# A change to a kernel

A Trainium2 kernel in raw Bass. Each change is traced through the code before it is run; then its result is given, and at the end why.

## The inputs

The reference program's inputs, by name, type and shape:

~~~text
x: float32 [64, 64, 1024]
cond_512: float32 [64, 128]
L0_cond_weights: float32 [4, 64, 64, 3]
L0_cond_biases: float32 [4, 64]
L0_cond_mod_w: float32 [4, 64, 128]
L0_cond_mod_b: float32 [4, 64]
L0_attn_Lambda_ri: float32 [64, 2]
L0_attn_p_ri: float32 [64, 2]
L0_attn_q_ri: float32 [64, 2]
L0_attn_Vc_ri: float32 [64, 64, 2]
L0_attn_Ct_ri: float32 [1, 64, 2]
L0_attn_Bp: float32 [64, 1]
L0_attn_D: float32 [1]
L0_attn_log_step: float32 [1]
L0_cond2_weights: float32 [4, 64, 64, 3]
L0_cond2_biases: float32 [4, 64]
L0_cond2_mod_w: float32 [4, 64, 128]
L0_cond2_mod_b: float32 [4, 64]
L0_ffn_W_base: float32 [1024, 1024]
L0_ffn_b_base: float32 [1024]
L0_ffn_W_router: float32 [8, 1024]
L0_ffn_A: float32 [8, 16, 1024]
L0_ffn_B: float32 [8, 1024, 16]
~~~

## The kernel

This version passes the check below. Parts that the changes do not touch are left out, as marked.

~~~python
import itertools
from contextlib import ExitStack
import numpy as np
import concourse.bass as bass
from concourse import mybir
F32 = mybir.dt.float32
FR = mybir.dt.float32r
I32 = mybir.dt.int32
U32 = mybir.dt.uint32
ALU = mybir.AluOpType
ACT = mybir.ActivationFunctionType
AX = mybir.AxisListType
B, C, L = 64, 64, 1024
# ... lines 14 to 21 left out
KT = L // P
# ... lines 23 to 25 left out
WCOLS = L + ER + E
CHUNKS = 29
CHUNK = KT * WCOLS // CHUNKS
# ... lines 29 to 39 left out
T_IN, T_S1, T_B1, T_S3, T_B2, T_S2, T_B3, T_S4, T_BETA, T_BETA4, T_C0, T_C1, NTAB = range(13)
# ... lines 41 to 43 left out
CHUNK_TURN = 3
LOW, HIGH = slice(0, C), slice(C, P)
HALF = (LOW, HIGH)
ALL = slice(0, P)
# ... lines 48 to 71 left out
def layouts(v):
# ... lines 73 to 101 left out
    a["x1w"] = x1.reshape(P, 2 * 2 * C)
# ... lines 103 to 123 left out
def build(nc, d, out):
    with ExitStack() as ctx:
# ... lines 126 to 130 left out
        sh.psum = [ctx.enter_context(nc.psum_tensor(f"psum{i}", [P, 2, 512], F32)) for i in range(4)]
# ... lines 132 to 141 left out
        sh.x1w = sb("x1w", [P, 2, 2, C])
# ... lines 143 to 146 left out
        sh.tabs = sb("tabs", [P, 2, NTAB, B])
# ... lines 148 to 189 left out
def edge_pairs():
    return ((LOW, 0, slice(2, 7, 2), LOW, slice(0, 3)), (LOW, 1, slice(0, 5, 2), LOW, slice(1, 4)),
            (LOW, 0, slice(3, 6, 2), HIGH, slice(0, 2)), (LOW, 1, slice(1, 6, 2), HIGH, slice(1, 4)),
            (HIGH, 0, slice(2, 7, 2), HIGH, slice(0, 3)), (HIGH, 1, slice(0, 5, 2), HIGH, slice(1, 4)),
            (HIGH, 0, slice(1, 6, 2), LOW, slice(0, 3)), (HIGH, 1, slice(1, 4, 2), LOW, slice(2, 4)))
# ... lines 195 to 200 left out
        ins = nc.gpsimd.tensor_copy(sh.xe[to, :, s, k], xg[frm, :, s, i])
# ... lines 202 to 205 left out
def edge_lay_first(nc, act, sh):
# ... lines 207 to 209 left out
    for to, s, k, frm, i in edge_pairs():
        ins = nc.scalar.activation(sh.xe[to, :, s, k], xg[frm, :, s, i], ACT.Copy)
# ... lines 212 to 215 left out
        ins = nc.tensor.matmul(bank[:, 0:EB * 10], sh.m0f[:, e // 2, q, :], sh.xe[:, :, :, 2 * q:2 * q + 5],
                               start=q == 0, stop=q == 1)
# ... lines 218 to 221 left out
        ins = nc.tensor.matmul(bank[:, 0:EB * 8], sh.em1[:, e // 2, q, :], sh.ae[:, :, :, q:q + 4], start=q == 0, stop=q == 1)
# ... lines 223 to 226 left out
        ins = nc.tensor.matmul(bank[LOW, 0:EB * 12], sh.em2[:, e // 2, q, :],
                               view(flat4(sh.de), q, (18, EB), (11, 2), (1, 6)), start=q == 0, stop=q == 1)
# ... lines 229 to 232 left out
        ins = nc.tensor.matmul(bank[LOW, 0:EB * 4], sh.em3[:, e // 2, q, :], sh.ee[:, :, :, q:q + 2], start=q == 0, stop=q == 2)
    ins.then_inc(sh.pe_edge, 1)
def edge_link(ve, sh, ins, read=None):
# ... lines 236 to 240 left out
def edge_tab(sh, e, i, n, rows=ALL):
    g = EB * (e % 2)
    return sh.tabs[rows, e // 2, i, g:g + EB].unsqueeze(2).unsqueeze(3).to_broadcast([rows.stop - rows.start, EB, 2, n])
def edge_scale(nc, ve, sh, e, src):
# ... lines 245 to 247 left out
    nc.vector.tensor_tensor(sh.xg[:, :, :], src, sh.tabs[:, e // 2, T_IN, g:g + EB].unsqueeze(2).to_broadcast([P, EB, 8]),
                            ALU.mult).then_inc(sh.edge_scaled, 1)
    nc.vector.tensor_scalar(sh.apadf[:, :, :], sh.tabs[:, e // 2, T_B1, g:g + EB].unsqueeze(2).to_broadcast([P, EB, 4]),
                            -1.0, None, ALU.mult)
def edge_ve0(nc, ve, sh, e, bank):
    V, c, g = nc.vector, e // 2, EB * (e % 2)
# ... lines 254 to 266 left out
def edge_double_first(nc, act, sh, bank):
    act.wait_ge(sh.edge_first, 1)
    for half, shift in ((LOW, 0), (HIGH, 1)):
        for src, odd in ((LOW, 0), (HIGH, 1)):
            o = shift + odd
            ins = nc.scalar.activation(sh.de[half, :, :, o:o + 7:2],
                                       bank[src, 0:EB * 8].rearrange("p (b s n) -> p b s n", s=2, n=4), ACT.Copy)
    ins.then_inc(sh.edge_up, 1)
def edge_ve1(nc, ve, sh, e, bank):
    V = nc.vector
# ... lines 277 to 282 left out
    edge_link(ve, sh, V.tensor_tensor(et, prod, edge_tab(sh, e, T_S2, 4), ALU.mult), (e, 1))
    edge_link(ve, sh, V.tensor_tensor(et, et, edge_tab(sh, e, T_B2, 4), ALU.add))
    g = EB * (e % 2)
    ins = V.tensor_tensor(corner, corner, sh.tabs[:, e // 2, T_C0:T_C0 + 2, g:g + EB].rearrange("p s b -> p b s"), ALU.add)
# ... lines 287 to 296 left out
    V = nc.vector
# ... lines 298 to 302 left out
        ins = V.tensor_tensor(view(flat4(sh.ee), 1, (8, EB), (3, 2), (1, 3), rows=half), et[:, :, :, odd:6:2],
                              edge_tab(sh, e, T_B3, 3, LOW), ALU.add)
    ins.then_inc(sh.edge_mid, 1)
def edge_ve3(nc, ve, sh, e, bank):
    V, c, g = nc.vector, e // 2, EB * (e % 2)
# ... lines 308 to 312 left out
        ins = V.tensor_scalar(sh.vfix[half, c, g:g + EB, :], et[:, :, :, odd], sh.vec[LOW, 1, c, 3:4], None, ALU.add)
    ins.then_inc(sh.vfix_ready, 1)
def program(nc, d, out, sb, sem, sh):
    psum, ident, m0f, m0_h, m0_l, cm_h, cm_l, w3T = sh.psum, sh.ident, sh.m0f, sh.m0_h, sh.m0_l, sh.cm_h, sh.cm_l, sh.w3T
    tabs, iota8, vec = sh.tabs, sh.iota8, sh.vec
    r_h, r_l, x1w = sh.r_h, sh.r_l, sh.x1w
# ... lines 319 to 322 left out
    wst = sb("wst", [P, CHUNK])
# ... lines 324 to 327 left out
    vbuf = sb("vbuf", [P, 2 * H + 2 * Q])
# ... lines 329 to 342 left out
    y1_h = sb("y1_h", [P, 2, 2, C], FR)
# ... lines 344 to 351 left out
    s_odd = xo[:, 0:3 * P].rearrange("p (j b c) -> p j b c", j=3, b=2)
# ... lines 353 to 416 left out
    wt_h = sb("wt_h", [P, KT * WCOLS], FR)
# ... lines 418 to 426 left out
    mid_ready, beta_ready, pe_beta, beta_tab = sem("mid_ready"), sem("beta_ready"), sem("pe_beta"), sem("beta_tab")
# ... lines 428 to 442 left out
    wst_in, w_hi, w_lo = sem("wst_in"), sem("w_hi"), sem("w_lo")
# ... lines 444 to 447 left out
    y1_hi, y1_lo, step1_done, c1_hi, c1_lo = sem("y1_hi"), sem("y1_lo"), sem("step1_done"), sem("c1_hi"), sem("c1_lo")
    step2_done, blur = sem("step2_done"), sem("blur")
    pair_done, pair_out, third_done, third_out = sem("pair_done"), sem("pair_out"), sem("third_done"), sem("third_out")
    v3_odd, v3_val, v3_fix, tr_done = sem("v3_odd"), sem("v3_val"), sem("v3_fix"), sem("tr_done")
    in_scaled = sem("in_scaled")
    u_hi, u_lo = sem("u_hi"), sem("u_lo")
    odd_out, sum_ready, s_hi, s_lo = sem("odd_out"), sem("sum_ready"), sem("s_hi"), sem("s_lo")
# ... lines 455 to 463 left out
    ps_x, ps_y = psum[2], psum[3]
# ... lines 465 to 471 left out
    def at(g, n=1, i=0):
        return n * g + i + 1
    def here(*tiles_):
        return all(0 <= g <= LAST for g in tiles_)
    def place(g):
        return g // TILES, g % TILES
    def one(t):
        return slice(t, t + 1)
    def batch(t, b):
        return slice(2 * t + b, 2 * t + b + 1)
    def batches(t):
        return slice(2 * t, 2 * t + 2)
# ... lines 484 to 488 left out
    def turn_is(i, *which):
        return i in which
# ... lines 491 to 521 left out
    def by_blocks(g):
        return here(g) and TILES < g < LAST
    def first(g):
        return here(g) and place(g)[0] == 0
    def second(g):
        return here(g) and place(g)[0] == 1
    def chunk(i):
        return 0 <= i - CHUNK_TURN < CHUNKS
# ... lines 530 to 539 left out
    with nc.Block() as block:
        @block.sync
        def _(sp):
            def loads():
# ... lines 544 to 547 left out
                sp.dma_start(x1w[:, :, :, :].rearrange("p c n o -> p (c n o)"), d["x1w"]).then_inc(x1w_in, 16)
# ... lines 549 to 567 left out
            def body(i):
                if first(i - 2):
# ... lines 570 to 574 left out
                if second(i - 2):
                    _, t = place(i - 2)
                    row = P * t
                    if turn_is(i - 2, LAST):
# ... lines 579 to 581 left out
                    else:
                        if turn_is(i - 2, LAST - 1):
# ... lines 584 to 587 left out
                if here(i + 2) and not turn_is(i, -2):
# ... lines 589 to 592 left out
                if first(i - 1):
# ... lines 594 to 597 left out
                if second(i - 1):
# ... lines 599 to 606 left out
                if turn_is(i, 0):
                    to_dram()
                if here(i + 1):
                    sp.wait_ge(blur, at(i + 1))
                    if not here(i):
                        sp.wait_ge(pads_ready, 1)
                    if here(i):
# ... lines 614 to 618 left out
                if turn_is(i, -1):
                    later_loads()
                if turn_is(i, 0):
                    from_dram()
                if chunk(i):
                    n = i - CHUNK_TURN
                    if n:
                        sp.wait_ge(w_lo, n)
                    sp.dma_start(wst[:, :], d["ffn"][:, n * CHUNK:(n + 1) * CHUNK]).then_inc(wst_in, 16)
                if turn_is(i, TILES):
                    sp.wait_ge(s_lo, TILES)
                    sp.dma_start(xo[:, :], d["ffn_B"]).then_inc(bt_in, 16)
                if second(i - 1):
# ... lines 632 to 650 left out
        def _(pool):
# ... lines 652 to 724 left out
            def pair_sums(g):
                pool.wait_ge(vm_lo, at(g, 2, 1))
                G.tensor_tensor(vs_f, vm_f[:, :, :, 0, :], vm_f[:, :, :, 1, :], ALU.add).then_inc(vs_sum, 1)
# ... lines 728 to 740 left out
            def body(i):
                if here(i):
                    pair_sums_low(i)
                if first(i - 1):
                    sum_low(i - 1)
                if here(i):
                    combined(i)
                if second(i - 1):
# ... lines 749 to 755 left out
                if turn_is(i, 3):
                    squares(1)
                if turn_is(i, 4):
                    mats_low(1)
                if turn_is(i, 5):
                    tap_sums(1)
                if turn_is(i, 7):
                    r_low(1)
                if turn_is(i, -1):
# ... lines 765 to 768 left out
                    pair_sums(0)
                else:
                    if here(i + 1):
                        pair_sums(i + 1)
                        column_sums_low(i + 1)
                    if here(i + 2):
# ... lines 775 to 777 left out
        def _(act):
            A = nc.scalar.activation
# ... lines 780 to 790 left out
            def roots_of(c):
                act.wait_ge(var_ready, c + 1)
                A(dema[:, c, :, :], demt[:, c, :, :], ACT.Sqrt).then_inc(root_ready, 1)
            def mats_high(c):
                act.wait_ge(cm1_in if c else cm_in, 16)
                A(cm_h[:, c, :, :], cmf[:, c, :, :], ACT.Copy).then_inc(mats_hi, 1)
            def terms_of(tasks):
                for to, terms in tasks:
                    for w, f, place_ in terms:
                        ins = A(place_, w, ACT.Copy, scale=f)
                ins.then_inc(em_first, 1)
            def rate_times_roots():
                act.wait_ge(rate_ready, 1)
                act.wait_ge(roots_in, 16)
                A(den, roots[:, 0:2, :], ACT.Copy, scale=stp[:, 4:5]).then_inc(rate_out, 1)
            def toeplitz():
                act.wait_ge(pe_toep, 1)
                act.wait_ge(kcol_pad, 1)
                A(kcol[:, 1:L + 1].rearrange("p (a b) -> p a b", a=2), ps_toep, ACT.Copy).then_inc(kcol_ready, 1)
                act.wait_ge(kcol_ready, 1)
                for r in range(2):
                    ins = A(sh.tail_h[:, r, :, :], tail(r), ACT.Copy)
                ins.then_inc(tail_hi, 1)
                A(toep_h[:, 0, :], kcol[:, 1:L + 1:2], ACT.Copy).then_inc(toep_hi, 1)
            def toeplitz_differences():
                act.wait_ge(tdif_ready, 1)
                A(toep_h[:, 1:3, :], tdif[:, :, :], ACT.Copy).then_inc(toep_hi, 1)
            def r_high(c):
                act.wait_ge(r_sum, 2 * c + 2)
                A(r_h[:, c, :, :], r_f[:, c, :, :], ACT.Copy).then_inc(r_hi, 1)
            loads()
            act.wait_ge(zero_set, 1)
            A(warm[:, :], zero[0:1, 0:1], ACT.Sqrt)
# ... lines 824 to 830 left out
            def pairs_high():
                act.wait_ge(m0_in, 16)
                A(m0_h[:, :, :, :], m0f[:, :, :, :], ACT.Copy).then_inc(mats_hi, 1)
            def tab(c, t, b, i):
                return tabs[:, c, i, batch(t, b)]
            def scaled1(g):
                c, t = place(g)
                if t == 0:
                    act.wait_ge(mid_ready, c + 1)
                    act.wait_ge(x1w_in, 16)
                for b in range(2):
                    ins = A(y1_h[:, :, b, :], x1w[:, c, :, :], ACT.Copy, scale=tab(c, t, b, T_S2))
                ins.then_inc(y1_hi, 1)
            def composed1(g):
                c, t = place(g)
                act.wait_ge(step1_done, at(g))
                for b in range(2):
                    ins = A(c1_h[:, :, b, :], ps_taps[:, :, b, :], ACT.Copy, scale=tab(c, t, b, T_S3))
                ins.then_inc(c1_hi, 1)
            def composed2(g):
                for b in range(2):
                    act.wait_ge(vm_in[b], 32 * (g + 1))
                    if g:
                        act.wait_ge(pair_done, at(g - 1, 2, b))
                    A(vm_h[:, b, :], vm_ff[:, b, :], ACT.Copy).then_inc(vm_hi, 1)
            def column_sums(g):
                act.wait_ge(as_sum, at(g))
                A(as_h[:, :, 0:Q], a_f[:, :, :], ACT.Copy).then_inc(as_hi, 1)
            def pair_sums(g):
                act.wait_ge(vs_sum, at(g))
                A(vs_h[:, :, :, :], vs_f, ACT.Copy).then_inc(vs_hi, 1)
            def inputs(g):
                c, t = place(g)
                act.wait_ge(xin_in, 16 * (g + 1))
                for b in range(2):
                    ins = A(xin[:, b, :], xin[:, b, :], ACT.Copy, scale=tab(c, t, b, T_IN))
                ins.then_inc(in_scaled, 1)
            def inputs_high(g):
                act.wait_ge(in_scaled, at(g))
                A(xs_h[:, :, 1:H + 1], xin[:, :, :], ACT.Copy).then_inc(in_hi, 1)
            def layer0(g):
                c, t = place(g)
                for b in range(2):
                    act.wait_ge(l0_done, at(g, 2, b))
                    if b == 0 and g:
                        act.wait_ge(as_lo, at(g - 1))
                    if b == 0 and group(g) is not None:
                        act.wait_ge(sh.apad_ready, group(g) + 1)
                    A(a_f[:, b, 0:1], sh.apad_h[:, c, batch(t, b), 1].bitcast(F32), ACT.Identity,
                      bias=sh.apad_l[:, c, batch(t, b), 1].bitcast(F32))
                    A(a_f[:, b, 1:Q], ps_x[:, b, 2:H:2], ACT.Copy, scale=tab(c, t, b, T_S1)).then_inc(a_odd, 1)
                    A(by_parity(a_h, b), ps_x[:, b, :].rearrange("p (m r) -> p r m", r=2), ACT.Copy, scale=tab(c, t, b, T_S1))\
                        .then_inc(a_hi, 1)
            def pads(g):
                c, t = place(g)
                act.wait_ge(a_hi, at(g, 2, 1))
                act.wait_ge(a_lo, at(g, 2, 1))
                for to, pad in ((a_h, sh.apad_h), (a_l, sh.apad_l)):
                    whole = to[:, :, :].rearrange("p b n -> p (b n)")
                    ins = A(view(whole, 0, (APW, 2), (Q + 1, 2), (1, 2)),
                            pad[:, c, batches(t), :].rearrange("p b (s n) -> p b s n", s=2).bitcast(F32), ACT.Copy)
                ins.then_inc(a_pad, 1)
            def row_ends(g):
                c, t = place(g)
                act.wait_ge(v3_val, at(g))
                if group(g) is not None:
                    act.wait_ge(sh.vfix_ready, group(g) + 1)
                A(v3[:, :, 0:H:H - 1], sh.vfix[:, c, batches(t), :], ACT.Copy).then_inc(v3_fix, 1)
            def pair_evacuated(g, b):
                c, t = place(g)
                act.wait_ge(pair_done, at(g, 2, b))
                if b == 0 and t == 0:
                    act.wait_ge(beta_tab, c + 1)
                A(view(vbuf, H * b, (2 * H + b - H * b, 2), (2, Q)), ps_pair.rearrange("p (r m) -> p r m", r=2), ACT.Identity,
                  scale=tab(c, t, b, T_S4), bias=tab(c, t, b, T_BETA)).then_inc(pair_out, 1)
            def third_evacuated(g):
                c, t = place(g)
                act.wait_ge(third_done, at(g, 2, 1))
                for b in range(2):
                    A(v3[:, b, 1:H:2], ps_third[:, Q * b:Q * b + Q], ACT.Identity, scale=tab(c, t, b, T_S4),
                      bias=tab(c, t, b, T_BETA4)).then_inc(third_out, 1)
            def turned(g):
                act.wait_ge(tr_done, at(g))
                if by_blocks(g):
# ... lines 915 to 923 stand in the diff
                inputs(0)
                inputs_high(0)
                composed1(0)
                edge_lay_first(nc, act, sh)
                act.wait_ge(den_ready, 1)
                A(tmp, den, ACT.Square).then_inc(sq_ready, 1)
                scaled1(1)
                terms_of(fold3())
                layer0(0)
                composed1(1)
                composed2(0)
                inputs(1)
                inputs_high(1)
                column_sums(0)
                pads(0)
                pair_sums(0)
                pair_evacuated(0, 0)
                scaled1(2)
                edge_double_first(nc, act, sh, ps_p)
                pair_evacuated(0, 1)
                third_evacuated(0)
                layer0(1)
                composed2(1)
                row_ends(0)
                column_sums(1)
                pads(1)
                inputs(2)
# ... lines 951 to 970 stand in the diff
                if turn_is(i, 1):
                    toeplitz_differences()
                if here(i):
                    pair_evacuated(i, 1)
                    third_evacuated(i)
                if turn_is(i, TILES + 1):
                    act.wait_ge(s4_done, TILES)
                    act.wait_ge(bt_in, 16)
                    A(bt_h, xo[:, :], ACT.Copy, scale=LORA).then_inc(bt_hi, 1)
                if here(i + 1):
                    layer0(i + 1)
                if by_blocks(i):
                    row_ends(i)
                if here(i + 1):
                    composed2(i + 1)
                    column_sums(i + 1)
                    pads(i + 1)
                if here(i) and not by_blocks(i):
                    row_ends(i)
                if second(i - 1):
                    _, t = place(i - 1)
                    act.wait_ge(gate_step, GATE * t + 4)
                    A(gate[:, 1:2], gate[:, 0:1], ACT.Exp).then_inc(act_exp, 1)
# ... lines 994 to 1004 stand in the diff
                    mats_high(1)
                if turn_is(i, 6):
                    r_high(1)
                if style(i, -1):
                    roots_of(1)
            first_turns()
            for i in range(1, 66):
                body(i)
        @block.vector
        def _(ve):
            V = nc.vector
            steps = [0]
            def link(ins):
                steps[0] += 1
                ins.then_inc(chain, 1)
                ve.wait_ge(chain, steps[0])
            def per_channel(i, c):
                return vec[:, i, c, :].unsqueeze(2).to_broadcast([P, NL, B])
            def styles(c):
                ve.wait_ge(pe_style, c + 1)
                link(V.tensor_tensor(sty[:, c, :, :], ps_style[c][:, 0:NL * B].rearrange("p (x b) -> p x b", b=B),
                                     per_channel(0, c), ALU.add))
                V.tensor_tensor(ssq[:, c, :, :], sty[:, c, :, :], sty[:, c, :, :], ALU.mult).then_inc(ssq_ready, 1)
            def variances(c):
                ve.wait_ge(pe_demod, c + 1)
                V.tensor_scalar(demt[:, c, :, :].rearrange("p a b -> p (a b)"), ps_demod[c][:, 0:NL * B], SCALE * SCALE, EPS,
                                ALU.mult, ALU.add).then_inc(var_ready, 1)
            def inverse(c):
                ve.wait_ge(root_ready, c + 1)
                link(V.reciprocal(dem[:, c, :, :], dema[:, c, :, :]))
            def newton(c):
                d_, a_ = dem[:, c, :, :], dema[:, c, :, :]
                link(V.tensor_tensor(a_, d_, d_, ALU.mult))
                link(V.tensor_tensor(a_, a_, demt[:, c, :, :], ALU.mult))
                link(V.tensor_scalar(a_, a_, -0.5, 1.5, ALU.mult, ALU.add))
                link(V.scalar_tensor_tensor(out=d_, in0=d_, scalar=SCALE, in1=a_, op0=ALU.mult, op1=ALU.mult))
            def scales(c):
                S = [sty[:, c, l, :] for l in range(NL)]
                D = [dem[:, c, l, :] for l in range(NL)]
                T = [tabs[:, c, i, :] for i in range(NTAB)]
                V.tensor_copy(T[T_IN], S[0])
                V.tensor_tensor(T[T_S2], S[1], S[2], ALU.mult)
                V.tensor_tensor(T[T_S3], D[2], S[3], ALU.mult).then_inc(mid_ready, 1)
                V.tensor_tensor(T[T_B1], D[1], vec[:, 1, c, 0:1].to_broadcast([P, B]), ALU.mult).then_inc(beta_ready, 1)
                V.tensor_tensor(T[T_S1], D[0], D[1], ALU.mult)
                link(V.tensor_copy(T[T_S4], D[3]))
            def shifts(c):
                T = [tabs[:, c, i, :] for i in range(NTAB)]
                V.tensor_tensor(T[T_B2], sty[:, c, 2, :], vec[:, 1, c, 1:2].to_broadcast([P, B]), ALU.mult)
                V.memset(tabs[:, c, T_C0:T_C0 + 2, :], 0.0)
                link(V.tensor_tensor(T[T_B3], sty[:, c, 3, :], vec[:, 1, c, 2:3].to_broadcast([P, B]), ALU.mult))
                V.tensor_scalar(tabs[LOW, c, T_C0, :], T[T_B2][LOW], -UP[0], None, ALU.mult)
                link(V.tensor_scalar(tabs[HIGH, c, T_C0 + 1, :], T[T_B2][HIGH], -UP[3], None, ALU.mult))
                link(V.tensor_scalar(T[T_B2], T[T_B2], sum(UP), None, ALU.mult))
            def through(c, l):
                ve.wait_ge(pe_beta, 3 * c + l + 1)
                x_, ps = xmid[:, c, :], ps_beta[c][:, B * l:B * l + B]
                scale, shift = ((T_S2, T_B2), (T_S3, T_B3), (T_S4, None))[l]
                link(V.tensor_tensor(x_, ps, tabs[:, c, scale, :], ALU.mult))
                beta_read[c, l] = steps[0]
                if l < 2:
                    V.tensor_tensor(x_, x_, tabs[:, c, shift, :], ALU.add).then_inc(beta_ready, 1)
                else:
                    link(V.tensor_tensor(x_, x_, vec[:, 1, c, 3:4].to_broadcast([P, B]), ALU.add))
                    V.tensor_scalar(tabs[:, c, T_BETA, :], x_, 0.5, None, ALU.mult)
                    V.tensor_scalar(tabs[:, c, T_BETA4, :], x_, 2.0, None, ALU.mult).then_inc(beta_tab, 1)
            x, n_, rr, pp = stp[:, 0:1], stp[:, 1:2], stp[:, 2:3], stp[:, 3:4]
            rate, lr, li = stp[:, 4:5], vecs[:, 0, 0:1], vecs[:, 0, 1:2]
            nlr, nli = stp[:, 5:6], stp[:, 6:7]
            def state_sum(c):
                link(V.tensor_tensor(prod[:, :], vc[:, :, c], bp, ALU.mult))
                link(V.tensor_reduce(yv[:, 0, c:c + 1], prod[:, :], AX.X, ALU.add))
            def state_vectors():
                link(V.tensor_copy(yv[:, 1, :], vecs[:, 1, :]))
                XS = [(vecs[:, xi, 0:1], vecs[:, xi, 1:2], va[:, 0, 2 * i:2 * i + 2], va[:, 1, 2 * i:2 * i + 2],
                       vb[:, 0, 2 * i:2 * i + 2]) for i, xi in enumerate((3, 2))]
                for xr_, xim, re, im, nim in XS:
                    V.tensor_scalar(re, yv[:, :, 0], xr_, None, ALU.mult)
                    last = V.tensor_scalar(im, yv[:, :, 1], xr_, None, ALU.mult)
# ... lines 1084 to 1116 left out
                link(V.tensor_copy(stpi[:, :], n_))
                link(V.tensor_scalar(stpi[:, :], stpi[:, :], 23, None, ALU.logical_shift_left))
            def step_scaled():
                V.tensor_tensor(rate, stpi[:, :].bitcast(F32), pp, ALU.mult).then_inc(rate_ready, 1)
            def denominators():
                ve.wait_ge(rate_out, 1)
                link(V.scalar_tensor_tensor(out=den, in0=roots[:, 2:4, :], scalar=nlr, in1=den, op0=ALU.mult, op1=ALU.add))
            def denominators_turned():
                V.scalar_tensor_tensor(out=den[:, 0, :], in0=roots[:, 3, :], scalar=li, in1=den[:, 0, :],
                                       op0=ALU.mult, op1=ALU.add)
                V.scalar_tensor_tensor(out=den[:, 1, :], in0=roots[:, 2, :], scalar=nli, in1=den[:, 1, :],
                                       op0=ALU.mult, op1=ALU.add).then_inc(den_ready, 1)
            def resolvents():
                ve.wait_ge(sq_ready, 1)
                link(V.tensor_tensor(tmp[:, 0, :], tmp[:, 0, :], tmp[:, 1, :], ALU.add))
                link(V.reciprocal(tmp[:, 1, :], tmp[:, 0, :]))
            def resolvents_scaled():
                V.tensor_tensor(res[:, 0, :], den[:, 0, :], tmp[:, 1, :], ALU.mult)
                V.scalar_tensor_tensor(out=res[:, 1, :], in0=den[:, 1, :], scalar=-1.0, in1=tmp[:, 1, :],
                                       op0=ALU.mult, op1=ALU.mult).then_inc(res_ready, 1)
                V.memset(kcol[:, 0:1], 0.0).then_inc(kcol_pad, 1)
            def times(re, im, ar, ai, br, bi):
                V.tensor_tensor(cx[:, 12, :], ar, br, ALU.mult)
                V.tensor_tensor(cx[:, 13, :], ai, bi, ALU.mult)
                V.tensor_tensor(cx[:, 14, :], ar, bi, ALU.mult)
                link(V.tensor_tensor(cx[:, 15, :], ai, br, ALU.mult))
                V.tensor_tensor(re, cx[:, 12, :], cx[:, 13, :], ALU.subtract)
                link(V.tensor_tensor(im, cx[:, 14, :], cx[:, 15, :], ALU.add))
            def transfer():
                ve.wait_ge(pe_F, 1)
                link(V.tensor_copy(fs[:, :, :].rearrange("p i (h j) -> p i h j", h=2),
                                   ps_ssm[:, 0:64].rearrange("p (j h i) -> p i h j", j=4, h=2)))
                F = [(fs[:, i, :], fs[:, 4 + i, :]) for i in range(4)]
                W = (opp[:, 0, :], opp[:, 1, :])
                Y = [cx[:, i, :] for i in range(12)]
                times(Y[0], Y[1], *F[1], *F[2])
                times(Y[2], Y[3], Y[0], Y[1], *W)
                times(Y[4], Y[5], *F[3], *W)
                link(V.tensor_scalar(Y[4], Y[4], 1.0, None, ALU.add))
                V.tensor_tensor(Y[6], Y[4], Y[4], ALU.mult)
                link(V.tensor_tensor(Y[7], Y[5], Y[5], ALU.mult))
                link(V.tensor_tensor(Y[6], Y[6], Y[7], ALU.add))
                link(V.reciprocal(Y[7], Y[6]))
                V.tensor_tensor(Y[4], Y[4], Y[7], ALU.mult)
                link(V.scalar_tensor_tensor(out=Y[5], in0=Y[5], scalar=-1.0, in1=Y[7], op0=ALU.mult, op1=ALU.mult))
                times(Y[8], Y[9], Y[2], Y[3], Y[4], Y[5])
                for c in range(2):
                    last = V.tensor_tensor(Y[10 + c], F[0][c], Y[8 + c], ALU.subtract)
                link(last)
                V.tensor_scalar(atv[:, 0, 0:8], Y[10], 2.0, None, ALU.mult)
                V.tensor_scalar(atv[:, 0, 8:16], Y[11], 2.0, None, ALU.mult)
                V.tensor_scalar(atv[:, 1, 0:8], Y[11], -2.0, None, ALU.mult)
                V.tensor_scalar(atv[:, 1, 8:16], Y[10], 2.0, None, ALU.mult).then_inc(at_ready, 1)
            def twiddles():
                ve.wait_ge(pe_dft, 1)
                link(V.tensor_copy(cx[:, 0:2, :], ps_ssm[:, 0:16].rearrange("p (a b) -> p a b", a=2)))
                times(zt[:, 0:8], zt[:, 8:16], cx[:, 0, :], cx[:, 1, :], twid[:, 0, :], twid[:, 1, :])
                V.memset(cx[:, 15, :], 0.0).then_inc(z_ready, 1)
            def transposed():
                ve.wait_ge(pe_zT, 1)
                V.tensor_copy(zT[:, :], ps_ssm[0:16, 0:P]).then_inc(zT_ready, 1)
            def kernel_out():
                ve.wait_ge(pe_K, 1)
                V.tensor_copy(kout[:, :], ps_ssm[0:8, 0:P]).then_inc(k_ready, 1)
                ve.wait_ge(k_ready, 1)
                V.tensor_tensor(kout[0:1, 0:1], kout[0:1, 0:1], skip[0:1, :], ALU.add).then_inc(k_ready, 1)
            def toeplitz():
                ve.wait_ge(kcol_ready, 1)
                V.tensor_tensor(tdif[:, 0, :], kcol[:, 0:L:2], kcol[:, 1:L + 1:2], ALU.subtract)
                V.tensor_tensor(tdif[:, 1, :], kcol[:, 2:L + 2:2], kcol[:, 1:L + 1:2], ALU.subtract).then_inc(tdif_ready, 1)
                ve.wait_ge(tail_hi, 1)
                for r in range(2):
                    ins = V.tensor_tensor(sh.tail_l[:, r, :, :], tail(r), sh.tail_h[:, r, :, :].bitcast(F32), ALU.subtract)
                ins.then_inc(toep_lo, 1)
                ve.wait_ge(toep_hi, 1)
                V.tensor_tensor(toep_l[:, 0, :], kcol[:, 1:L + 1:2], toep_h[:, 0, :].bitcast(F32), ALU.subtract).then_inc(toep_lo, 1)
            def toeplitz_differences():
                ve.wait_ge(tdif_ready, 1)
                ve.wait_ge(toep_hi, 2)
# ... lines 1196 to 1201 stand in the diff
                                                 in1=y1_h[:, :, b, :].bitcast(F32), op0=ALU.mult, op1=ALU.subtract)
                ins.then_inc(y1_lo, 1)
            def composed1(g):
                c, t = place(g)
                ve.wait_ge(c1_hi, at(g))
                for b in range(2):
                    ins = V.scalar_tensor_tensor(out=c1_l[:, :, b, :], in0=ps_taps[:, :, b, :],
                                                 scalar=tabs[:, c, T_S3, batch(t, b)], in1=c1_h[:, :, b, :].bitcast(F32),
                                                 op0=ALU.mult, op1=ALU.subtract)
                ins.then_inc(c1_lo, 1)
            def composed_out(g):
                ve.wait_ge(step2_done, at(g))
                if g:
                    ve.wait_ge(vm_in[0], 32 * g)
                    ve.wait_ge(vm_in[1], 32 * g)
                V.tensor_copy(vv[:, :, :], ps_step[:, 0:7 * C].rearrange("p (k c) -> p k c", c=C)).then_inc(blur, 1)
            def composed2(g):
                for b in range(2):
                    ve.wait_ge(vm_hi, at(g, 2, b))
                    V.tensor_tensor(vm_l[:, b, :], vm_ff[:, b, :], vm_h[:, b, :].bitcast(F32), ALU.subtract).then_inc(vm_lo, 1)
            def layer0(g):
                c, t = place(g)
                for b in range(2):
                    ve.wait_ge(a_hi, at(g, 2, b))
                    V.scalar_tensor_tensor(out=by_parity(a_l, b), in0=ps_x[:, b, :].rearrange("p (m r) -> p r m", r=2),
                                           scalar=tabs[:, c, T_S1, batch(t, b)], in1=by_parity(a_h, b).bitcast(F32),
                                           op0=ALU.mult, op1=ALU.subtract).then_inc(a_lo, 1)
                ve.wait_ge(a_odd, at(g, 2, 1))
                for b in range(2):
                    ins = V.scalar_tensor_tensor(out=a_f[:, b, :], in0=ps_x[:, b, 1:H:2],
                                                 scalar=tabs[:, c, T_S1, batch(t, b)], in1=a_f[:, b, :],
                                                 op0=ALU.mult, op1=ALU.add)
# ... lines 1234 to 1241 stand in the diff
            def turn(g, n0, n1):
                if n0 == 0:
                    ve.wait_ge(v3_fix, at(g))
                    ve.wait_ge(a_lo, at(g + 1, 2, 1))
                    ve.wait_ge(as_sum, at(g + 1))
                for n in range(n0, n1):
                    frm, to = slice(32 * (n % 4), 32 * (n % 4) + 32), slice(32 * (n // 4), 32 * (n // 4) + 32)
                    ins = V.transpose(ps_x[to, :, :].rearrange("p b (k n) -> p b k n", n=P)[:, :, :, frm],
                                      v3[frm, :, :].rearrange("p b (k n) -> p b k n", n=P)[:, :, :, to])
# ... lines 1251 to 1256 stand in the diff
            def residual(g):
                ve.wait_ge(xr_in, 16 * (g + 1))
                ve.wait_ge(s4_tail, at(g))
                V.tensor_tensor(xr[:, :, 3 * P:H], ps_tail.rearrange("p (q n) -> p q n", q=2), xr[:, :, 3 * P:H], ALU.add)\
                    .then_inc(x1_tail, 1)
                ve.wait_ge(x1_tail, at(g))
                ve.wait_ge(s4_both, at(g))
                V.tensor_tensor(xr[:, :, :], ps_p.unsqueeze(1).to_broadcast([P, 2, H]), xr[:, :, :], ALU.add)\
                    .then_inc(x1_both, 1)
                ve.wait_ge(x1_both, at(g))
                ve.wait_ge(s4_done, at(g))
                V.tensor_tensor(xr[:, :, :], ps_q[:, :, :], xr[:, :, :], ALU.add).then_inc(x1_ready, 1)
            def router_begin(k):
                g = GATE * k
                ve.wait_ge(pe_gate, k + 1)
                V.tensor_copy(logit[:, :], ps_p[:, ER:ER + E]).then_inc(gate_step, 1)
                ve.wait_ge(gate_step, g + 1)
                V.tensor_copy(hw[:, :], ps_p[:, 0:ER])
                V.max(top[:, :], logit[:, :]).then_inc(gate_step, 1)
                ve.wait_ge(gate_step, g + 2)
                V.memset(topf[:, :], 0.0)
                V.max_index(topi[:, :], top[:, :], logit[:, :]).then_inc(gate_step, 1)
            def router_end(k):
                g = GATE * k
                V.tensor_tensor(gate[:, 0:1], top[:, 1:2], top[:, 0:1], ALU.subtract).then_inc(gate_step, 1)
                ve.wait_ge(gate_step, g + 3)
                V.tensor_copy(topf[:, :], topi[:, :]).then_inc(gate_step, 1)
                ve.wait_ge(act_exp, k + 1)
                V.tensor_scalar(gate[:, 2:3], gate[:, 1:2], 1.0, None, ALU.add).then_inc(gate_step, 1)
                ve.wait_ge(gate_step, g + 6)
                V.reciprocal(gate[:, 3:4], gate[:, 2:3]).then_inc(gate_step, 1)
                ve.wait_ge(gate_step, g + 7)
                V.tensor_tensor(gate[:, 4:5], gate[:, 1:2], gate[:, 3:4], ALU.mult)
                V.tensor_scalar(wexp[:, 0, :], iota8[:, :], topf[:, 0:1], gate[:, 3:4], ALU.is_equal, ALU.mult)\
                    .then_inc(gate_step, 1)
                ve.wait_ge(gate_step, g + 8)
                V.tensor_scalar(wexp[:, 1, :], iota8[:, :], topf[:, 1:2], gate[:, 4:5], ALU.is_equal, ALU.mult)\
                    .then_inc(gate_step, 1)
                ve.wait_ge(gate_step, g + 9)
                V.tensor_tensor(wexp[:, 0, :], wexp[:, 0, :], wexp[:, 1, :], ALU.add).then_inc(gate_step, 1)
                ve.wait_ge(gate_step, g + 10)
                hv = hw[:, :].rearrange("p (e r) -> p e r", r=R)
                V.tensor_tensor(hv, hv, wexp[:, 0, :].unsqueeze(2).to_broadcast([P, E, R]), ALU.mult)\
                    .then_inc(hw_ready, 1)
            def lora(k):
                ve.wait_ge(pe_hwT, k + 1)
                V.tensor_copy(hwT_h, ps_hwT).then_inc(hwT_hi, 1)
                ve.wait_ge(hwT_hi, k + 1)
                V.tensor_tensor(hwT_l, ps_hwT, hwT_h.bitcast(F32), ALU.subtract).then_inc(hwT_lo, 1)
            def output(k):
                ve.wait_ge(xo_ready, k + 1)
                if by_thirds(k):
                    for m, (ps, o, n) in enumerate(sums):
                        ve.wait_ge(pe_out, parts(k, m))
                        V.tensor_tensor(xo[:, o:o + n], ps, xo[:, o:o + n], ALU.add).then_inc(out_part, 1)
                else:
                    ve.wait_ge(pe_out, k + 1)
                    for ps, o, n in sums:
                        ins = V.tensor_tensor(xo[:, o:o + n], ps, xo[:, o:o + n], ALU.add)
                    ins.then_inc(out_ready, 1)
            def first_turns():
                step_reduced()
                state_sum(0)
                state_sum(1)
                ve.wait_ge(style_in, 48)
                styles(0)
                step_rate()
                variances(0)
                step_scaled()
                inverse(0)
                newton(0)
                scales(0)
                ve.wait_ge(x1w_in, 16)
                scaled1(0)
                ve.wait_ge(ends_in, 16)
                edge_scale(nc, ve, sh, 0, xgA[:, 0:EB, :])
                denominators()
                composed1(0)
# ... lines 1335 to 1339 left out
                scaled1(1)
# ... lines 1341 to 1352 left out
                scaled1(2)
# ... lines 1354 to 1361 left out
            def inserted(i):
# ... lines 1363 to 1369 left out
                if turn_is(i, 5):
# ... lines 1371 to 1385 left out
            def body(i):
                if here(i - 1):
                    turned(i - 1)
                if first(i - 1):
                    even_and_odd(i - 1)
                if turn_is(i, 1):
                    toeplitz()
                if here(i + 1):
                    composed_out(i + 1)
                if here(i + 2):
                    scaled1(i + 2)
                if turn_is(i, 1):
                    toeplitz_differences()
                if chunk(i - 1):
                    n = i - 1 - CHUNK_TURN
                    o = slice(n * CHUNK, (n + 1) * CHUNK)
                    ve.wait_ge(w_hi, n + 1)
                    V.tensor_tensor(wt_l[:, o], wst[:, :], wt_h[:, o].bitcast(F32), ALU.subtract).then_inc(w_lo, 1)
                if turn_is(i, TILES + 1):
# ... lines 1405 to 1407 left out
                if second(i - 1):
                    inserted(i)
                if here(i + 1):
                    layer0(i + 1)
                if not second(i - 1):
                    inserted(i)
                if by_blocks(i):
                    turn(i, 0, 4)
                if second(i - 1):
                    router_begin(place(i - 1)[1])
                if by_blocks(i):
                    turn(i, 4, 10)
                if second(i - 1):
                    router_end(place(i - 1)[1])
                if here(i + 1):
                    composed2(i + 1)
                if first(i - 1):
                    residual(i - 1)
                if here(i + 2):
                    composed1(i + 2)
                if second(i - 1):
                    lora(place(i - 1)[1])
                if by_blocks(i):
                    turn(i, 10, 16)
                if second(i - 1):
# ... lines 1433 to 1437 left out
        def _(pe):
# ... lines 1439 to 1458 left out
            def constant(c, l):
                pe.wait_ge(wsum_step, 2 * c + 2)
                pe.wait_ge(beta_ready, 3 * c + l + 1)
                nc.tensor.matmul(ps_beta[c][:, B * l:B * l + B], wsum[:, l, c, :, :].rearrange("p a b -> p (a b)"),
                                 xmid[LOW, c, :] if l else tabs[LOW, c, T_B1, :], start=True, stop=True).then_inc(pe_beta, 1)
# ... lines 1464 to 1488 left out
            def layer0(g):
# ... lines 1490 to 1493 left out
                for b in range(2):
                    product(ps_x[:, b, :], [(m0_h[:, c, q, :], m0_l[:, c, q, :], xs_h[:, b, q:q + H], xs_l[:, b, q:q + H])
                                            for q in range(2)], True, True).then_inc(l0_done, 1)
            def step1(g):
# ... lines 1498 to 1501 left out
                for lag in range(2):
                    ins = product(ps_step[:, P * lag:P * (lag + 2)],
                                  [(cm_h[:, c, lag, :], cm_l[:, c, lag, :], y1_h[:, :, :, :].rearrange("p n b o -> p (n b o)"),
# ... lines 1505 to 1535 left out
            def turn(g):
                pe.wait_ge(v3_fix, at(g))
                for b in range(2):
                    for j in range(4):
                        ins = nc.tensor.transpose(ps_x[:, b, P * j:P * j + P], v3[:, b, P * j:P * j + P], ident[:, :])
                ins.then_inc(tr_done, 1)
# ... lines 1542 to 1562 left out
            def ffn(n, js=range(KT)):
                ps, o, w = thirds[n]
                return product(ps, [(*rows(j), wt_h[:, WCOLS * j + o:WCOLS * j + o + w], wt_l[:, WCOLS * j + o:WCOLS * j + o + w])
                                    for j in js], js[0] == 0, False)
            def ffn_by_parts(g):
                ps, o, w = thirds[0]
                pe.wait_ge(u_hi, at(g))
                for j in range(KT):
                    for wt in (wt_h, wt_l):
                        nc.tensor.matmul(ps, rows(j)[0], wt[:, WCOLS * j + o:WCOLS * j + o + w], start=j == 0 and wt is wt_h,
                                         stop=False, skip_group_check=True)
                pe.wait_ge(u_lo, at(g))
                for j in range(KT):
                    ins = nc.tensor.matmul(ps, rows(j)[1], wt_h[:, WCOLS * j + o:WCOLS * j + o + w], start=False, stop=False,
# ... lines 1577 to 1624 left out
            def body(i):
                if here(i):
                    if first(i - 2):
                        pe.wait_ge(x1_tail, i - 1)
                    pair(i, 0)
                if here(i + 1):
                    step2(i + 1)
                if here(i):
# ... lines 1633 to 1651 left out
                if here(i + 1):
                    if here(i - 1):
                        pe.wait_ge(u_lo, at(i - 1))
                        if first(i - 1):
                            pe.wait_ge(sum_ready, at(i - 1))
                    layer0(i + 1)
                if first(i - 1):
# ... lines 1659 to 1663 left out
                if second(i - 1):
                    _, t = place(i - 1)
                    if turn_is(i - 1, LAST):
# ... lines 1667 to 1672 left out
                    elif not turn_is(i - 1, LAST):
                        pe.wait_ge(out_ready, t)
                    (ffn_by_parts(i - 1) if turn_is(i - 1, LAST) else ffn(0)).then_inc(pe_gate, 1)
                    if turn_is(i - 1, LAST):
                        pe.wait_ge(out_part, 3)
                    ffn(1)
                if here(i + 2):
                    if here(i + 1):
                        pe.wait_ge(blur, at(i + 1))
                    step1(i + 2)
                if second(i - 1):
                    _, t = place(i - 1)
                    if by_blocks(i):
# ... lines 1686 to 1688 left out
                    if here(i):
                        pe.wait_ge(pair_out, at(i, 2, 1))
                    nc.tensor.transpose(ps_hwT, hw[:, :], ident[:, :]).then_inc(pe_hwT, 1)
                    if turn_is(i - 1, LAST):
# ... lines 1693 to 1698 left out
                    elif turn_is(i - 1, LAST - 1):
# ... lines 1700 to 1704 left out
                    else:
                        ffn(2, range(KT // 2, KT))
                        pe.wait_ge(hwT_lo, t + 1)
                        if turn_is(i, TILES + 1):
# ... lines 1709 to 1712 left out
                if here(i) and not by_blocks(i):
                    if here(i + 1):
                        pe.wait_ge(a_lo, at(i + 1, 2, 1))
                        pe.wait_ge(as_sum, at(i + 1))
                    if not turn_is(i, LAST):
# ... lines 1718 to 1742 left out
~~~

## The check

Each version is built for the chip and then run in the instruction-level simulator with its race detector on. The run must end, and the outputs must be finite and agree with the reference within bounds. A version can fail by a data race, a semaphore race, a deadlock, NaN or inf, wrong values, a read of memory that it has not written, or a refusal by the build. The simulator fills memory that was never written with NaN and refuses most reads of bytes that still belong to an earlier tile.

## Change 1, to the kernel above

~~~diff
--- before.py
+++ after.py
@@ -915,9 +915,6 @@
                     act.wait_ge(pe_out, place(g)[1])
                 A(u_h[:, :, :, :].rearrange("m k b c -> m b k c"), ps_x[:, :, :].rearrange("m b (k c) -> m b k c", c=C), ACT.Copy)\
                     .then_inc(u_hi, 1)
-            def odd_times(g):
-                A(s_odd.rearrange("m j b c -> m b j c"),
-                  ps_x[:, :, :].rearrange("m b (j q c) -> m b j q c", q=2, c=C)[:, :, 0:3, 0, :], ACT.Copy).then_inc(odd_out, 1)
             def first_turns():
                 scaled1(0)
                 pairs_high()
@@ -951,20 +948,24 @@
                 inputs_high(2)
                 composed1(2)
             def body(i):
-                if second(i):
+                if turn_is(i, 1):
                     pair_sums(i)
-                if here(i - 1):
+                if by_blocks(i - 1):
+                    if here(i):
+                        pair_evacuated(i, 0)
                     turned(i - 1)
-                if first(i - 1):
-                    odd_times(i - 1)
-                if turn_is(i, 1):
-                    toeplitz()
-                if first(i):
-                    pair_sums(i)
-                if here(i):
-                    pair_evacuated(i, 0)
-                if here(i + 2):
-                    scaled1(i + 2)
+                else:
+                    if here(i - 1):
+                        turned(i - 1)
+                    if turn_is(i, 1):
+                        toeplitz()
+                    if here(i):
+                        pair_evacuated(i, 0)
+                if chunk(i - 1):
+                    n = i - 1 - CHUNK_TURN
+                    o = slice(n * CHUNK, (n + 1) * CHUNK)
+                    act.wait_ge(wst_in, 16 * (n + 1))
+                    A(wt_h[:, o], wst[:, :], ACT.Copy).then_inc(w_hi, 1)
                 if first(i - 1):
                     act.wait_ge(sum_ready, at(i - 1))
                     A(s_h[:, :, :].rearrange("m j (b c) -> m j b c", b=2), s_sum, ACT.Copy).then_inc(s_hi, 1)
@@ -994,11 +995,8 @@
                 if here(i + 2):
                     inputs(i + 2)
                     inputs_high(i + 2)
-                if chunk(i):
-                    n = i - CHUNK_TURN
-                    o = slice(n * CHUNK, (n + 1) * CHUNK)
-                    act.wait_ge(wst_in, 16 * (n + 1))
-                    A(wt_h[:, o], wst[:, :], ACT.Copy).then_inc(w_hi, 1)
+                if here(i + 1):
+                    pair_sums(i + 1)
                 if here(i + 2):
                     composed1(i + 2)
                 if turn_is(i, 2):
@@ -1196,6 +1194,12 @@
                 V.tensor_tensor(toep_l[:, 1:3, :], tdif[:, :, :], toep_h[:, 1:3, :].bitcast(F32), ALU.subtract).then_inc(toep_lo, 1)
             def scaled1(g):
                 c, t = place(g)
+                if g > 2:
+                    if t == 0:
+                        ve.wait_ge(mid_ready, c + 1)
+                    for b in range(2):
+                        ins = V.tensor_scalar(y1_h[:, :, b, :], x1w[:, c, :, :], tabs[:, c, T_S2, batch(t, b)], None, ALU.mult)
+                    ins.then_inc(y1_hi, 1)
                 ve.wait_ge(y1_hi, at(g))
                 for b in range(2):
                     ins = V.scalar_tensor_tensor(out=y1_l[:, :, b, :], in0=x1w[:, c, :, :], scalar=tabs[:, c, T_S2, batch(t, b)],
@@ -1234,8 +1238,6 @@
                 ins.then_inc(as_sum, 1)
             def turned(g):
                 ve.wait_ge(u_hi, at(g))
-                if first(g):
-                    ve.wait_ge(odd_out, at(g))
                 V.tensor_tensor(u_l[:, :, :, :].rearrange("m k b c -> m b k c"),
                                 ps_x[:, :, :].rearrange("m b (k c) -> m b k c", c=C),
                                 u_h[:, :, :, :].rearrange("m k b c -> m b k c").bitcast(F32), ALU.subtract).then_inc(u_lo, 1)
@@ -1251,6 +1253,9 @@
                 if n1 == 16:
                     ins.then_inc(tr_done, 1)
             def even_and_odd(g):
+                V.tensor_copy(s_odd.rearrange("m j b c -> m b j c"),
+                              ps_x[:, :, :].rearrange("m b (j q c) -> m b j q c", q=2, c=C)[:, :, 0:3, 0, :]).then_inc(odd_out, 1)
+                ve.wait_ge(odd_out, at(g))
                 V.tensor_tensor(s_sum.rearrange("m j b c -> m b j c"),
                                 ps_x[:, :, :].rearrange("m b (j q c) -> m b j q c", q=2, c=C)[:, :, 0:3, 1, :],
                                 s_odd.rearrange("m j b c -> m b j c"), ALU.add).then_inc(sum_ready, 1)
~~~

### Trace

1. The hunks, in order.
 - ACT `odd_times` goes. It read `ps_x`, wrote `s_odd` and incremented `odd_out`.
 - ACT `body` head: `pair_sums(i)` stays only for turn 1. For `by_blocks(i - 1)`, `pair_evacuated(i, 0)` moves ahead of `turned(i - 1)`. `scaled1(i + 2)` goes. The chunk cast (`wst`, `wt_h`, `w_hi`) now runs one turn later, near the head.
 - ACT `body` tail: the old chunk cast goes and `pair_sums(i + 1)` is added before `composed1(i + 2)`.
 - DVE `scaled1`: for `g > 2` it writes `y1_h` and increments `y1_hi`.
 - DVE `turned`: the `odd_out` wait goes.
 - DVE `even_and_odd`: a copy `ps_x` to `s_odd` with `odd_out`, then a wait.

2. `odd_out`. The old increments came once per tile of the first pass. The new copy does the same and waits `at(g)` = g+1: 1 at g=0, 32 at g=31. The call is under `if first(i - 1)`, so the count matches. The sum reads `s_odd` only after that wait, so the same-engine read-after-write has the semaphore that the Trainium skill's VectorE page demands.

3. Does ACT still read `ps_x` while DVE reads it? ACT `turned(g)` reads it and increments `u_hi`; DVE `turned` begins with `ve.wait_ge(u_hi, at(g))`, and the new copy follows it on the strict FIFO. The removed wait guarded against a second ACT read, which no longer exists. ACT's next visible `ps_x` access is `layer0(i + 1)` behind `l0_done`. PE writes there only after `pe.wait_ge(sum_ready, at(i - 1))`, and `sum_ready` comes after the copy.

4. Who else uses `s_odd` and `s_sum`? The previous reader of `s_odd` shown is the DVE sum of tile g-1, earlier in the same queue. `s_sum` is read by ACT for `s_h` and by Pool's low part. Could DVE overwrite it too early now that `odd_out` does not come from ACT? `residual(g-1)` in DVE body g waits `s4_done`, which needs both halves of `s` consumed, and `even_and_odd(g)` is in body g+1. The load into `xo` at turn 32 waits `s_lo` = 32, after the last sum. Any early alias of `xo` is in omitted lines. The copy is legal: one PSUM input, SBUF output.

5. `y1_h` on DVE. First trip is i=1, g=3. ACT makes g=0,1,2 in `first_turns`, so `y1_hi` is 3, and DVE `scaled1(2)` waited for 3. Then DVE raises it to 4 and waits 4. No ACT increment is left that could meet this wait. A middle trip, g=20, waits 21; the last, g=63, waits 64.

6. Is PE finished with `y1_h` of g-1 when DVE writes g? ACT used to know through `step1_done`. DVE has `composed1(g-1)` earlier in its queue, with `ve.wait_ge(c1_hi, at(g))`; ACT increments `c1_hi` only after `act.wait_ge(step1_done, at(g))`. For g=20, in body 18, `composed1(19)` was in body 17. For g=3 the needed `composed1(2)` falls in omitted `first_turns` lines; body 1 starts with tile 3, so it must precede. The write is ordered.

7. Waits that went with ACT `scaled1`: `x1w_in` and `mid_ready`. DVE has `ve.wait_ge(x1w_in, 16)` in `first_turns`. `mid_ready` is now a DVE wait on a DVE increment, at g=32 in body 30, for 2. Could DVE wait for its own future? The old DVE `scaled1(32)` in the same place waited for `y1_hi`, which ACT raised only after `mid_ready` ≥ 2, so `scales(1)` must already have been issued. Shapes are [P,2,C] on both sides, with a [P,1] scalar. DVE already writes FR high parts (`hwT_h`), and the low part is computed from the stored high one, so values hold.

8. `pair_sums` order on ACT. The sequence is 0 in `first_turns`, 1 at the head of body 1, 2 at its tail, through 63 at the tail of body 62. None is missed or doubled. Does `vs_h` of tile i still have readers when i+1 is written? ACT has passed `third_evacuated(i)`, `act.wait_ge(third_done, at(g, 2, 1))`; the product bodies are omitted, but the third product is the one for the sums. Pool's `pair_sums_low(i)` precedes Pool's `pair_sums(i + 1)`, and PE needs the low part before `third_done`.

9. Can the new tail position deadlock? ACT body i waits `vs_sum` of i+1 from Pool body i. Pool needs `combined(i)`, fed by `pair_out` and `third_out`, both issued earlier on ACT, and `vm_lo` of i+1. DVE `composed2(i + 1)` needs `vm_hi`, also earlier on ACT, and `router_end` needs `act_exp`, earlier too; `turn(i, …)` needs `v3_fix` from `row_ends(i)`, earlier. DVE's `c1_hi` wait for `composed1(i + 2)` stands after `composed2(i + 1)`. No cycle there.

10. ACT work after the new wait: `mats_high(1)` at turn 2 against Pool `mats_low(1)` at turn 4; `r_high(1)` at turn 6 against `r_low(1)` at turn 7. Both are a turn or more ahead. `roots_of(1)` at `style(i, -1)` would close a cycle only if DVE's `inverse(1)` stood in `inserted` of that same turn; those lines are left out, and nothing printed says so.

11. `pair_evacuated(i, 0)` ahead of `turned(i - 1)`, i = 34 to 63. `vbuf` of tile i-1 is read by Pool for `v3`; ACT passed `act.wait_ge(v3_val, at(g))` in `row_ends(i - 1)`, so the read is over. `v3` itself is written only in `third_evacuated`, still after `tr_done`. Could `pair_done` need `u_hi` of i-1? PE body i begins with `pair(i, 0)`; its `u_lo` wait comes later. At i=33 and 64 the else branch keeps the old order.

12. Chunks. SP loads n=i-3 in body i after `w_lo` ≥ n; ACT casts n=i-4 and DVE subtracts n=i-4, both in body i. At i=4: chunk 0, waits 16, then `w_hi` 1, `w_lo` 1. At i=20: chunk 16, waits 272. At i=32: chunk 28, waits 464. `wst` is reloaded only after DVE's subtraction, itself after `w_hi`. ACT's cast no longer needs SP's same-turn load. The first `ffn` is in body 33.

13. Weighing. The riskiest new access is DVE's write of `y1_h` for g ≥ 3, ordered behind PE by `ve.wait_ge(c1_hi, at(g))` in `composed1`. The residual doubt is a cycle through omitted lines of `inserted` or Pool's second-pass work. The forecast is that the version passes.

Verdict before the run: it passes the check (chance of passing: 86 in 100).

### Result

The version failed with a data race.

~~~text
RaceCondition: Single-core race (core 0)
WRITE(vbuf) without proper synchronization with prior op READ(vbuf) which is DVE instruction #930, but this WRITE is only synchronized with DVE instructions through #929.
Prior Instruction I-7107 : DVE StreamTranspose out=[dt.float32@psum2_set+65600:[[1024, 32], [128, 8], [1, 32]]] in=[dt.float32@vbuf_set+98368:[[1536, 32], [128, 8], [1, 32]]] 
Current Instruction I-4061 : ACT Activation wait:S[pair_done]>=69 out=[dt.float32@vbuf_set:[[1536, 128], [1024, 2], [2, 256]]] in=[dt.float32@psum3_set:[[1024, 128], [1, 512]], dt.float32@tabs_set+1284:[[1536, 128], [1, 1]], dt.float32@tabs_set+1220:[[1536, 128], [1, 1]], 0] func=ActivationFunctionType.Identity  update:S[pair_out]++1
~~~

## Trying a fix

The current instruction is ACT's `pair_evacuated(i, 0)`: `pair_done` ≥ 69 is `at(34, 2, 0)`, so tile 34. It writes the even elements 0 to 510 of `vbuf`, and again from 1024. The prior instruction, DVE #930, transposes from offset 98368 = 64·1536 + 64 in eight blocks of 128. That is `v3[frm, ...]` with both slices at 64, n = 10 of `turn(33, 10, 16)`, so `v3` occupies the first 1024 elements of `vbuf`. The write is ordered only through #929. The change moved the evacuation ahead of `turned(i - 1)`, whose wait for the turn likely held `tr_done`; `v3_val` covers only Pool's work. ACT must know that all sixteen transposes are over before this write. A `tr_done` wait ahead of the moved call supplies that and keeps its new place before the cast.

~~~diff
--- before.py
+++ after.py
@@ -952,4 +952,5 @@
                     pair_sums(i)
                 if by_blocks(i - 1):
+                    act.wait_ge(tr_done, at(i - 1))
                     if here(i):
                         pair_evacuated(i, 0)
~~~

`tr_done` rises on the last of the sixteen transposes; `at(i - 1)` is 34 at i = 34 and 63 at i = 63, so every read of `v3` for tile i-1 precedes the write. The wait adds no cycle: what `turn(i - 1, 10, 16)` needs from ACT, `v3_fix` among it, is raised by the end of ACT's previous body. `turned(i - 1)` stood first before the change. The remaining risk is a second fault in the later turns that this race hid, which seems small because the first pass ran. Chance of passing: 90 in 100.

The patched version passed the check.

The run confirms the cure: ACT writes `vbuf` only after all sixteen transposes; it was not run on a chip. The wait gives up any overlap of this evacuation with the turn, but keeps it before the cast. "`turned(i - 1)` stood first" is false: `pair_sums(i)` stood ahead of it under `if second(i):`. The "likely" is not needed, since `act.wait_ge(tr_done, at(g))` is printed in `turned`.

## Why change 1 failed

The rule comes from the message and from the Trainium skill's overview: engines run independently, and only a semaphore orders their accesses. Before the change, `turned(i - 1)` ran ahead of `pair_evacuated(i, 0)`, and its wait on `tr_done` protected the write. A chip could transpose tile 34's even columns into tile 33, so the harm is real.

The trace in hindsight. Step 11 went wrong: "`v3` itself is written only in `third_evacuated`". It treated `vbuf` and `v3` as separate and checked only Pool's read. The definition of `v3` is not printed, but its layout shows through: `vbuf` has 2H + 2Q columns, `third_evacuated` fills only `v3[:, b, 1:H:2]`, and `view(vbuf, H * b, …, (2, Q))` fills the even columns 0 to 510 for b = 0 and 512 to 1022 for b = 1. These are the complement inside the first 2H columns.

The step named `tr_done` only as still ahead of `third_evacuated`, and did not ask whether the moved write to `vbuf` had needed that wait inside `turned` too. `row_ends` writes `v3` as well, at `v3[:, :, 0:H:H - 1]`, so the sentence was false even for the name `v3`. Step 13 then named `y1_h` the riskiest access, although the moved write to `vbuf` had lost a wait. The patched version gives that wait back.

To carry over. When an access is moved ahead of a call on the same queue, list the waits inside that call and find every conflicting access, of another engine or of the same one, that they ordered before it: readers and writers for a moved write, writers for a moved read, and in PSUM also any access of another engine, reads included, to the same bank and quadrant. Include those that reach the buffer through a view under another name. Each of them needs a wait, or for the same engine's own accesses a wait or an explicit drain, that still stands ahead of the moved access; only PE's own matmuls and transposes have queue order among themselves, which is enough except across row tiles.
